# A change to a kernel

A Trainium2 kernel in raw Bass. Each change is traced through the code before it is run; then its result is given, and at the end why.

## The inputs

From the reference program:

~~~python
kernel_name = 'mk_conv_seq_d2_conv_nchw96_r4_490bd8'
~~~

The reference program's inputs, by name, type and shape:

~~~text
x: float32 [4, 24, 64, 64]
L0_conv_rpb_table: float32 [225, 3]
L0_conv_qkv_w: float32 [72, 24]
L0_conv_qkv_b: float32 [72]
L0_conv_proj_w: float32 [24, 24]
L0_conv_proj_b: float32 [24]
L0_conv_norm1_g: float32 [24]
L0_conv_norm1_b: float32 [24]
L0_conv_norm2_g: float32 [24]
L0_conv_norm2_b: float32 [24]
L0_conv_pin_w: float32 [126, 24]
L0_conv_dw_w: float32 [126, 1, 3, 3]
L0_conv_pout_w: float32 [24, 63]
L1_conv_w1: float32 [24, 24]
L1_conv_b1: float32 [24]
L1_conv_g1: float32 [24]
L1_conv_be1: float32 [24]
L1_conv_m1: float32 [24]
L1_conv_v1: float32 [24]
L1_conv_wg: float32 [48, 48]
L1_conv_bg: float32 [48]
L1_conv_gg: float32 [48]
L1_conv_beg: float32 [48]
L1_conv_mg: float32 [48]
L1_conv_vg: float32 [48]
L1_conv_w2: float32 [24, 48]
L1_conv_b2: float32 [24]
L1_conv_g2: float32 [24]
L1_conv_be2: float32 [24]
L1_conv_m2: float32 [24]
L1_conv_v2: float32 [24]
L1_conv_wf1: float32 [96, 24]
L1_conv_bf1: float32 [96]
L1_conv_wf2: float32 [24, 96]
L1_conv_bf2: float32 [24]
~~~

## The kernel

This version passes the check below. Parts that the changes do not touch are left out, as marked.

~~~python
from contextlib import ExitStack
import concourse.bass as bass
from concourse import mybir
F32 = mybir.dt.float32
F32R = mybir.dt.float32r
ALU = mybir.AluOpType
ACT = mybir.ActivationFunctionType
AX = mybir.AxisListType
B, C, H, W = 4, 24, 64, 64
NT = H * W
WS, SHIFT = 8, 4
NH, HD = 3, 8
HID = 63
BC = B * C
G2 = 2 * C
F4 = 4 * C
CH = 512
NCH = NT // CH
WT = WS * WS
NREG = 4
KX = BC + 1 + NREG
TOK = CH // 128
GR = TOK * B
TAP_RUNS = (((0, 0, 3), (3, 3, 2)), ((0, 6, 3), (3, 5, 1)))
TA, TB = 5, 4
MASKED = -100.0
LN_EPS, BN_EPS = 1e-5, 1e-5
PACK = {
# ... lines 29 to 40 left out
PACK_W = _at
PACK_LOADS = (0, PACK_AT["rpb"], PACK_AT["wproj"], PACK_W)
(V_N1G, V_N1B, V_B1, V_G1, V_BE1, V_M1, V_V1, V_B2, V_G2, V_BE2, V_M2, V_V2, V_BF2, V_BNEPS) = range(14)
PAD = 128
PLANES4, PLANES5 = (((m + 1) * WS - SHIFT) * W * C // NT for m in (4, 5))
PLACES = (((0, 0), (0, 1)), ((0, 2), (1, 2)), ((1, 1), (1, 0)))
VW = 2 * 2 * HD + 2
def build(nc, xw, xt, feat, pack, out):
    scratch = nc.dram_tensor("scratch", [B, PAD + C * NT + PAD], F32, kind="Internal").ap()
    with ExitStack() as ctx:
        def sb(stack, name, shape, dt=F32):
            return stack.enter_context(nc.sbuf_tensor(name, shape, dt))
        def sem(name):
            return ctx.enter_context(nc.semaphore(name))
        psum = ctx.enter_context(nc.psum_tensor("psum", [128, 8 * 512], F32))
        def bank(n, cols=512):
            return psum[:, 512 * n:512 * n + cols]
        pk = sb(ctx, "pk", [128, PACK_W])
        x1 = sb(ctx, "x1", [BC, H, W])
        small = sb(ctx, "small", [128, 16])
        wca = sb(ctx, "wca", [C * TA, 128])
        wcb = sb(ctx, "wcb", [C * TB, 128])
        sta = sb(ctx, "sta", [C * TA, 2, NT])
        stb = sb(ctx, "stb", [C * TB, 2, NT])
        def wt(name, c0=0, c1=None):
            r, c = PACK[name]
            a = PACK_AT[name]
            return pk[0:r, a + c0:a + (c if c1 is None else c1)]
        def vec(n):
            return wt("vecs", n, n + 1)
        wf1r = sb(ctx, "wf1r", [BC, 2, B * F4], F32R)
        stacked = [sta[0:BC, 0, :], stb[0:BC, 0, :]]
        att = ExitStack()
        xin = sb(att, "xin", [KX, NT])
        xtok = sb(att, "xtok", [128, NCH, GR * C])
        biasr = sb(att, "biasr", [128, 2, 2, NH * WT], F32R)
        posr = sb(att, "posr", [128, 128], F32R)
        cen = sb(att, "cen", [128, 2, GR, C])
        cen2 = sb(att, "cen2", [128, 2, GR, C])
# ... lines 80 to 89 left out
        stq = sb(att, "stq", [128, 2, 2, WS, 128])
# ... lines 91 to 100 left out
        late = ExitStack()
# ... lines 102 to 108 left out
        xj = sb(late, "xj", [BC, 2, CH])
        gg = sb(late, "gg", [BC, 2, 2, CH])
        x3 = sb(late, "x3", [BC, 2, CH])
        x3r = sb(late, "x3r", [BC, 2, 2, CH], F32R)
        gf = sb(late, "gf", [128, 2, 3, CH])
        yo = sb(late, "yo", [BC, 2, CH])
        late.close()
        first_x_in, x_in, channels_in, rows_in = (sem(n) for n in ("first_x_in", "x_in", "channels_in", "rows_in"))
        first_in, bias_in, weights_in = sem("first_in"), sem("bias_in"), sem("weights_in")
        zeroed = sem("zeroed")
        bias_high, bias_ready = sem("bias_high"), sem("bias_ready")
        roots_ready, folding, folded = sem("roots_ready"), sem("folding"), sem("folded")
        shift_made, shift_ready = sem("shift_made"), sem("shift_ready")
        sum_ready, cen_ready, sqr_ready, ssq_ready, var_ready, rstd_ready, xhat_ready, xs_turned, xs_ready = (
# ... lines 123 to 132 left out
        y_stored = [sem(f"y_stored{par}") for par in range(2)]
# ... lines 134 to 137 left out
        rz_ready, ot_ready, out_turned, mt_ready, projected, x1s_ready, x1_ready = (
            sem(n) for n in ("rz_ready", "ot_ready", "out_turned", "mt_ready", "projected", "x1s_ready", "x1_ready"))
        bordered = sem("bordered")
        pads_in, stack_in, edged = sem("pads_in"), [sem(f"stack_in{j}") for j in range(2)], sem("edged")
        conv_made, gelu_ready, gated_ready = sem("conv_made"), sem("gelu_ready"), sem("gated_ready")
        pout_made, x2_ready, w1_made, h_ready = sem("pout_made"), sem("x2_ready"), sem("w1_made"), sem("h_ready")
        h_doubled = sem("h_doubled")
        wf1_high, x3_sum, x3_high = sem("wf1_high"), sem("x3_sum"), sem("x3_high")
        hpart_ready, hmin_ready = sem("hpart_ready"), sem("hmin_ready")
        near_ready, xj_ready, wg_made, gg_ready = (
            sem(n) for n in ("near_ready", "xj_ready", "wg_made", "gg_ready"))
        w2_made, x3_ready, wf1_made, gf_ready, wf2_made, yo_ready = (
            sem(n) for n in ("w2_made", "x3_ready", "wf1_made", "gf_ready", "wf2_made", "yo_ready"))
        xj_in = [sem(f"xj_in{par}") for par in range(2)]
        stored = [sem(f"stored{par}") for par in range(2)]
        S1, T1, S2, T2, SG, TG, BF = 0, 1, 2, 3, 4, 5, 6
        R1, R2, RG, ROOT = 9, 10, 11, 12
        def col(n, rows=BC):
            return small[0:rows, n:n + 1]
        def wait(eng, s, count):
            if isinstance(count, int) and count <= 0:
                return
            eng.wait_ge(s, count)
        def chunk(buf, n):
            return buf[:, bass.ts(n, CH)]
        def keys_of(i, par):
            base = kmv[:, par, 0, i, :]
            dst = bass.AP(base.tensor, base.offset, [
                base.ap[0], [2 * NH * WT, WS // 2], [NH * WT + (NH - 1 - 2 * i) * WT, 2], [1, WT]])
            return dst, bank(7).rearrange("p (w e t) -> p w e t", e=2, t=WT)
        def gain_of(m):
            if isinstance(m, int) and m == NCH - 1:
                return xhat[:, :, :].rearrange("p k (b c) -> p (k b) c", c=C)
            return gained[:, :, :]
        def shift_of(par):
            shift = wt("shift2").unsqueeze(1).unsqueeze(1).to_broadcast([128, TOK, B, C])
            return (ytok[:, par].rearrange("p b (k c) -> p k b c", c=C),
                    cen2[:, par].rearrange("p (k b) c -> p k b c", b=B), shift)
        RUNS = tuple((stack, k, t, n) for stack, runs in zip((sta, stb), TAP_RUNS) for k, t, n in runs)
        def y_count(m):
            return 16 * (m // 2 + 2)
        def load_copies(queue, b, runs, c0, c1):
            for stack, k, t, n in runs:
                src = scratch[b]
                off = PAD + (t // 3 - 1) * W + t % 3 - 1 + c0 * NT
                src = bass.AP(src.tensor, src.offset + off, [[NT, c1 - c0], [1, n], [1, NT]])
                queue.dma_start(stack[C * k + n * c0:C * k + n * c1, b % 2, :], src).then_inc(stack_in[b % 2], 16)
        def stack_count(b):
            return 16 * len(RUNS) * (b // 2 + 1 + 2 * (b % 2 == 0))
        block = ctx.enter_context(nc.Block())
        @block.sync
        def _(sp):
            tokens = xtok[:, :, :].rearrange("p m n -> p (m n)")
            two = 2 * GR * C
            p0, p1, p2, p3 = PACK_LOADS
            sp.dma_start(tokens[:, 0:two], xt[:, 0:two]).then_inc(first_x_in, 16)
            sp.dma_start(pk[:, p0:p1], pack[:, p0:p1]).then_inc(first_in, 16)
            sp.dma_start(xin[BC:KX, :], feat).then_inc(rows_in, 16)
            sp.dma_start(pk[:, p1:p2], pack[:, p1:p2]).then_inc(bias_in, 16)
            sp.dma_start(tokens[:, two:], xt[:, two:]).then_inc(x_in, 16)
            sp.dma_start(pk[:, p2:p3], pack[:, p2:p3]).then_inc(weights_in, 16)
            sp.dma_start(xin[0:BC, :], xw).then_inc(channels_in, 16)
            sp.dma_start(bass.AP(scratch.tensor, 0, [[2 * PAD + C * NT, B], [PAD + C * NT, 2], [1, PAD]]),
                         feat[0:1, 0:2 * B * PAD].rearrange("o (b e n) -> (o b) e n", b=B, e=2))\
                .then_inc(pads_in, 16)
            def store_y(m, par):
                if isinstance(m, int) and m == NCH - 1:
                    sp.wait_ge(last_y, 1)
                else:
                    sp.wait_ge(y_ready, m + 1)
                at = (8 * m - SHIFT) * W
                parts = [(slice(0, 128), at, y_stored[par])]
                if isinstance(m, int) and m == 0:
                    parts = [(slice(0, 64), NT + at, wrap_stored), (slice(64, 128), 0, y_stored[par])]
                for own, token, done in parts:
                    if done is not wrap_stored and len(parts) > 1:
                        sp.wait_ge(wrap_stored, 16)
                    count = TOK * (own.stop - own.start)
                    dst = scratch[:, PAD:PAD + C * NT].rearrange("b (t c) -> b t c", c=C)[:, bass.ds(token, count), :]
# ... lines 217 to 223 left out
            for m in (4, 5):
                sp.wait_ge(y_stored[m % 2], y_count(m))
            load_copies(sp, 0, RUNS, PLANES4, PLANES5)
            store_y(6, 0)
            store_y(7, 1)
            for m in (6, 7):
                sp.wait_ge(y_stored[m % 2], y_count(m))
            load_copies(sp, 0, RUNS[:2], PLANES5, C)
            for b in range(1, B):
                if b >= 2:
                    sp.wait_ge(conv_made, NCH * (b - 1))
                load_copies(sp, b, RUNS, 0, C)
            out_rows = out.rearrange("b c h w -> (b c) (h w)")
            def place_xj(c):
                sp.wait_ge(xj_ready, c + 1)
                for p in range(2):
                    own, other = slice(G2 * p, G2 * p + G2), slice(G2 * (1 - p), G2 * (1 - p) + G2)
                    sp.dma_start(chunk(stacked[p], c)[other], xj[own, c % 2, :]).then_inc(xj_in[c % 2], 16)
            place_xj(1)
            for c in range(NCH):
                if c + 2 < NCH:
                    place_xj(c + 2)
                sp.wait_ge(yo_ready, c + 1)
                sp.dma_start(out_rows[:, c * CH:(c + 1) * CH], yo[:, c % 2, :]).then_inc(stored[c % 2], 16)
            for par in range(2):
                sp.wait_ge(stored[par], 16 * NCH // 2)
        @block.gpsimd
        def _(pool):
            g = nc.gpsimd
            g.memset(stq[:], 0.0)
            g.memset(power[:], -0.5).then_inc(y_stored[0], 16)
            g.memset(mt[:], 1.0).then_inc(y_stored[1], 16)
            g.memset(val[:], 0.0).then_inc(zeroed, 1)
            pool.wait_ge(zeroed, 1)
            blocks = val[:, :, :, :, :, :].rearrange("k a t p n c -> k (a t p n) c")
            for x in range(2):
                l = g.memset(blocks[64 * x:64 * x + 64, :, 2 * 2 * HD + x:2 * 2 * HD + x + 1], 1.0)
            l.then_inc(zeroed, 1)
            pool.wait_ge(zeroed, 2)
            def root(k, n, varied, done):
                pool.wait_ge(varied, n)
                g.tensor_tensor(rstd[:, k, :], var[:, k, :], power[:, :], ALU.pow).then_inc(done, 1)
            def with_gain(m, par):
                pool.wait_ge(cen2_ready, m + 1)
                g.tensor_tensor(gained[:, :, :], cen2[:, par],
                                wt("gain2").unsqueeze(1).to_broadcast([128, GR, C]), ALU.mult)\
                    .then_inc(gained_ready, 1)
            def second_norm(i, par):
                m = 2 * i + par
                with_gain(m, par)
                if not (isinstance(m, int) and m >= 6):
                    root(1, m + 1, var2_ready, rstd2_ready)
                pool.wait_ge(norm2_ready, m + 1)
                pool.wait_ge(y_stored[par], 16 * (i + 1))
                g.tensor_tensor(*shift_of(par), ALU.add).then_inc(y_ready, 1)
            def keep_x1(m, par):
                pool.wait_ge(x1s_ready, m + 1)
                r0 = 8 * m - SHIFT
                if isinstance(m, int) and m == 0:
                    g.tensor_copy(x1[:, H - SHIFT:H, :], x1s[:, par, 0:SHIFT])
                    g.tensor_copy(x1[:, 0:8 - SHIFT, :], x1s[:, par, SHIFT:8]).then_inc(x1_ready, 1)
                else:
                    g.tensor_copy(x1[:, bass.ds(r0, 8), :], x1s[:, par]).then_inc(x1_ready, 1)
            pool.wait_ge(weights_in, 16)
            def step(i, par, first=True, before=True, second=True):
                m = 2 * i + par
                if first:
                    root(0, m + 3, var_ready, rstd_ready)
                if second:
                    second_norm(i - 1, par)
                if before:
                    keep_x1(m - 1, 1 - par)
# ... lines 296 to 303 left out
            keep_x1(7, 1)
            def sub_near(i, par):
                c = 2 * i + par
                pool.wait_ge(near_ready, 2 * (c + 1))
                if isinstance(c, int) and c == 2:
                    pool.wait_ge(wg_made, 2)
                else:
                    wait(pool, xj_in[par], 32 * (i - 1 + par))
                g.tensor_tensor(xj[:, par, :], chunk(stacked[0], c), near[:, par].rearrange("p r w -> p (r w)"),
                                ALU.subtract).then_inc(xj_ready, 1)
            sub_near(0, 1)
            sub_near(1, 0)
            sub_near(1, 1)
            with pool.Fori(2, 4) as i:
                for par in range(2):
                    sub_near(i, par)
        @block.tensor
        def _(pe):
            mm = nc.tensor.matmul
            def make_qk(m, par):
                pe.wait_ge(xs_ready, m + 1)
                wait(pe, rows_ready, m + 1)
                wait(pe, x1s_ready, m - 2)
                mm(bank(6), wt("wq"), xs[:, par, :], start=True, stop=True).then_inc(q_made, 1)
                mm(bank(7), wt("wk"), xs[:, par, :], start=True, stop=True).then_inc(k_made, 1)
            def make_v(m, par):
                for odd, (free, made) in enumerate(((stq_ready, v0_made), (kmv_ready, v1_made))):
                    pe.wait_ge(free, m + 1)
                    for w in range(WS // 2):
                        t0 = (2 * w + odd) * WT
                        l = mm(bank(6 + odd)[0:WT, BC * w:BC * w + BC], xs[:, par, t0:t0 + WT], wt("wv"),
                               start=True, stop=True)
                    l.then_inc(made, 1)
            def turn_xhat(m):
                pe.wait_ge(xhat_ready, m + 1)
                for k in range(TOK):
                    l = nc.tensor.transpose(bank(7)[0:BC, 128 * k:128 * k + 128], xhat[:, k, :], wt("eye"))
                l.then_inc(xs_turned, 1)
            def turn_x1(m, par):
                pe.wait_ge(x1s_ready, m + 1)
                rows = x1s[:, par].rearrange("b r w -> b (r w)").rearrange("b (p k) -> b k p", k=TOK)
                for k in range(TOK):
                    l = nc.tensor.transpose(bank(7)[:, BC * k:BC * k + BC], rows[:, k, :],
                                            wt("eye", 0, BC)[0:BC])
                l.then_inc(x1_turned, 1)
# ... lines 349 to 361 left out
            def turn(t, w0):
                pe.wait_ge(diff_ready, 2 * (t + 1))
                wait(pe, probs_ready, t)
                for p in range(2):
                    for k in range(3):
                        at = 384 * p + 128 * k
                        l = nc.tensor.transpose(psum[:, 1024 + at:1024 + at + 128],
                                                diff[:, (w0 // 2) % 2, p, 128 * k:128 * k + 128], wt("eye"))
                l.then_inc(turned, 1)
# ... lines 371 to 384 left out
            def turn_out(m, par):
                pe.wait_ge(ot_ready, 2 * m + 2)
                flat = ot[:, par].rearrange("k a n c -> k (a n c)")
                for k in range(4):
                    l = nc.tensor.transpose(bank(6)[0:BC, 128 * k:128 * k + 128], flat[:, BC * k:BC * k + BC],
                                            wt("eye"))
                l.then_inc(out_turned, 1)
            def project(m):
                pe.wait_ge(mt_ready, m + 1)
                src = mt[:, :].rearrange("k (t j q) -> k j t q", j=2, q=WT)
                dst = bank(6)[0:BC].rearrange("k (t e q) -> k e t q", e=2, q=WT)
                for e in range(2):
                    for j in range(2):
                        at = BC * (2 * e + j)
                        l = mm(dst[:, e], wt("wproj", at, at + BC), src[:, j], start=(j == 0), stop=(j == 1))
                l.then_inc(projected, 1)
            def attend(m, par, coming=True, after=True, before=True, second=True):
                for l in range(4):
                    t = 4 * m + l
                    if after or l < 3:
                        turn(t + 1, (2 * l + 2) % WS)
                    if after or l < 2:
                        for e in range(2):
                            if l < 2:
                                scores(m, 2 * l + 4 + e, par)
                            else:
                                scores(m + 1, 2 * l - 4 + e, 1 - par)
                    if l == 0 and after:
                        make_qk(m + 1, 1 - par)
                    if l == 1 and after:
                        make_v(m + 1, 1 - par)
                    if l == 2:
                        pe.wait_ge(val_ready, m + 2 if after else m + 1)
                        if before:
                            turn_out(m - 1, 1 - par)
                        if second:
                            turn_x1(m - 2, par)
                    if l == 3:
                        if before:
                            project(m - 1)
                        if coming:
                            if second:
                                pe.wait_ge(cen2_ready, m - 1)
                            turn_xhat(m + 2)
                    mix(m, l, par)
# ... lines 430 to 459 left out
            def gated_out(n):
                pe.wait_ge(gated_ready, (B - 1) * NCH + n + 1)
                wait(pe, x2_ready, n - 1)
                for p in range(2):
                    l = mm(bank(4 + n % 2)[0:BC], wt("pout", BC * p, BC * p + BC), chunk(gated[:, p, :], n),
                           start=(p == 0), stop=(p == 1))
                l.then_inc(pout_made, 1)
            def first_product(n):
                pe.wait_ge(x2_ready, n + 1)
                wait(pe, h_doubled, n - 1)
                mm(bank(6 + n % 2)[0:BC], wt("w1"), chunk(x2, n), start=True, stop=True).then_inc(w1_made, 1)
            for b in range(B):
                pe.wait_ge(edged, b + 1)
# ... lines 473 to 485 left out
            def grapher_in_first():
                for p in range(2):
                    mm(bank(p)[0:BC], wt("wgh", BC * p, BC * p + BC), chunk(stacked[0], 0), start=True, stop=False)
                pe.wait_ge(xj_ready, 1)
                for p in range(2):
                    mm(bank(p)[0:BC], wt("wgx", BC * p, BC * p + BC), xj[:, 0, :], start=False, stop=True)\
                        .then_inc(wg_made, 1)
            def grapher_in(i, par):
                pe.wait_ge(xj_in[par], 32 * (i + par))
                wait(pe, gg_ready, 2 * (2 * i + par))
                for p in range(2):
                    mm(bank(p)[0:BC], wt("wg", BC * p, BC * p + BC), chunk(stacked[p], 2 * i + par),
                       start=True, stop=True).then_inc(wg_made, 1)
            def grapher_out(c, par):
                wait(pe, x3_ready, c)
                for p in range(2):
                    pe.wait_ge(gg_ready, 2 * c + p + 1)
                    l = mm(bank(2)[0:BC], wt("w2", BC * p, BC * p + BC), gg[:, par, p, :],
                           start=(p == 0), stop=(p == 1))
                l.then_inc(w2_made, 1)
            def mlp_in(c, par):
                pe.wait_ge(x3_ready, c + 1)
                wait(pe, gf_ready, 3 * c)
                for f in range(3):
                    for n, (part, x_part) in enumerate(((0, 0), (1, 0), (0, 1))):
                        l = mm(bank(3 + f), wf1r[:, part, 128 * f:128 * f + 128], x3r[:, par, x_part, :],
                               start=(n == 0), stop=(n == 2))
                    l.then_inc(wf1_made, 1)
            def mlp_out(c, par):
                wait(pe, yo_ready, c)
                for f in range(3):
                    pe.wait_ge(gf_ready, 3 * c + f + 1)
                    l = mm(bank(6)[0:BC], wt("wf2", BC * f, BC * f + BC), gf[:, par, f, :],
                           start=(f == 0), stop=(f == 2))
                l.then_inc(wf2_made, 1)
            for f in range(3):
                l = mm(bank(3)[:, f:f + 1], wt("wf1", 128 * f, 128 * f + 128), col(T2), start=True, stop=True)
            l.then_inc(shift_made, 1)
            grapher_in_first()
            pe.wait_ge(h_doubled, NCH)
            grapher_out(0, 0)
            grapher_in(0, 1)
            mlp_in(0, 0)
            with pe.Fori(0, 3) as i:
                for u in range(2):
                    c = 2 * i + 1 + u
                    par = (1 + u) % 2
                    grapher_out(c, par)
                    mlp_out(c - 1, 1 - par)
                    grapher_in(i + 1, u)
                    mlp_in(c, par)
            grapher_out(7, 1)
            mlp_out(6, 0)
            mlp_in(7, 1)
            mlp_out(7, 1)
        @block.scalar
        def _(act):
            a = nc.scalar.activation
            def square(k, m, par, centred, done):
                act.wait_ge(centred, m + 1)
                if k == 0:
                    wait(act, ssq_ready, m)
                a(sqr[:, k], (cen2 if k else cen)[:, par], ACT.Square).then_inc(done, 1)
            def take_xs(m, par):
                act.wait_ge(xs_turned, m + 1)
                wait(act, v1_made, m - 1)
                a(xs[0:BC, par, :], bank(7)[0:BC], ACT.Identity, bias=vec(V_N1B), scale=vec(V_N1G))\
                    .then_inc(xs_ready, 1)
# ... lines 554 to 569 left out
            def take_v(m, par):
                wait(act, mixed, 4 * (m - 1))
                act.wait_ge(v0_made, m + 1)
                act.wait_ge(v1_made, m + 1)
                for k, halves in enumerate(PLACES):
                    for x, (odd, i) in enumerate(halves):
                        v = bank(6 + odd)[0:WT, 0:4 * BC].rearrange("k (x j c) -> k x j c", j=2, c=C)
                        dst = val[64 * x:64 * x + 64, par, :, :, k, 0:4 * HD]\
                            .rearrange("k t p (j c) -> k (t p) j c", j=2)[:, :, :, HD * x:HD * x + HD]
                        l = a(dst, v[:, :, :, HD * i:HD * i + HD], ACT.Copy)
                l.then_inc(val_ready, 1)
            def take_out(m):
                act.wait_ge(out_turned, m + 1)
                wait(act, projected, m)
                a(mt[0:BC, :], bank(6)[0:BC], ACT.Copy).then_inc(mt_ready, 1)
            def exps(t, pp):
                act.wait_ge(turned, t + 1)
                wait(act, mixed, t - 1)
                a(pt[:, pp, :], psum[:, 1024:1024 + 768], ACT.Exp).then_inc(probs_ready, 1)
            def attend(m, par, coming=True, after=True, before=True, second=True):
                for l in range(4):
                    if after or l < 3:
                        exps(4 * m + l + 1, (l + 1) % 2)
                    if l == 0 and after:
                        take_qk(m + 1, 1 - par)
                    if l == 1:
                        if coming:
                            square(0, m + 2, par, cen_ready, sqr_ready)
                        if after:
                            take_v(m + 1, 1 - par)
                    if l == 2 and before:
                        take_out(m - 1)
                    if l == 3:
                        if second:
                            square(1, m - 2, par, cen2_ready, sqr2_ready)
                        if coming:
                            take_xs(m + 2, par)
                    if l == 3 and not after:
                        act.wait_ge(pads_in, 16)
                        for n in (3, 4):
                            act.wait_ge(y_stored[n % 2], y_count(n))
                        load_copies(act, 0, RUNS, 0, PLANES4)
# ... lines 612 to 618 left out
            a(col(R2), vec(V_V2), ACT.Sqrt, bias=vec(V_BNEPS))
            a(col(RG), wt("vecs_g", 4, 5), ACT.Sqrt, bias=vec(V_BNEPS)).then_inc(roots_ready, 1)
            take_xs(0, 0)
            act.wait_ge(zeroed, 2)
# ... lines 623 to 640 left out
            for m in (6, 7):
                act.wait_ge(y_stored[m % 2], y_count(m))
            load_copies(act, 0, RUNS[2:], PLANES5, C)
            def normed(n):
                act.wait_ge(w1_made, n + 1)
                for x, done in zip(stacked, (h_ready, h_doubled)):
                    a(chunk(x, n), bank(6 + n % 2)[0:BC], ACT.Identity, bias=col(T1), scale=col(S1)).then_inc(done, 1)
            act.wait_ge(folded, 1)
            for u in range(B * NCH):
                act.wait_ge(conv_made, u + 1)
                wait(act, gated_ready, u - 3)
                a(gel[:, u % 4, :], bank(u % 4)[0:64], ACT.Gelu).then_inc(gelu_ready, 1)
                c = u - (B - 1) * NCH
                if c >= 2:
                    normed(c - 2)
            normed(NCH - 2)
            normed(NCH - 1)
            def gelu_g(c, par):
                wait(act, w2_made, c - 1)
                for p in range(2):
                    act.wait_ge(wg_made, 2 * c + p + 1)
                    a(gg[:, par, p, :], bank(p)[0:BC], ACT.Gelu, bias=col(TG), scale=col(SG)).then_inc(gg_ready, 1)
            def gelu_f(c, par):
                wait(act, wf2_made, c - 1)
                for f in range(3):
                    act.wait_ge(wf1_made, 3 * c + f + 1)
                    a(gf[:, par, f, :], bank(3 + f), ACT.Gelu, bias=small[:, BF + f:BF + f + 1]).then_inc(gf_ready, 1)
            gelu_g(0, 0)
            act.wait_ge(shift_ready, 1)
            def gelus(i):
                for u in range(2):
                    gelu_g(2 * i + u + 1, 1 - u)
                    gelu_f(2 * i + u, u)
# ... lines 674 to 680 left out
        def _(dve):
# ... lines 682 to 701 left out
            def variance(k, m):
                squared_, summed, done = ((sqr_ready, ssq_ready, var_ready), (sqr2_ready, ssq2_ready, var2_ready))[k]
                dve.wait_ge(squared_, m + 1)
                v.tensor_reduce(squares[:, k, :], sqr[:, k], AX.X, ALU.add).then_inc(summed, 1)
                dve.wait_ge(summed, m + 1)
                v.tensor_scalar(var[:, k, :], squares[:, k, :], 1.0 / C, LN_EPS, ALU.mult, ALU.add).then_inc(done, 1)
# ... lines 708 to 725 left out
                def by_head(w):
                    return bank(w % 2, 2 * NH * WT).rearrange("p (g k) -> p g k", k=WT)
# ... lines 728 to 765 left out
            def copy_rows(m, par):
                wait(dve, v1_made, m - 1)
                v.tensor_copy(xs[BC:KX, par, :], chunk(xin[BC:KX], m)).then_inc(rows_ready, 1)
            def attend(m, par, coming=True, after=True, before=True, second=True):
                def ahead(l):
                    if after or l < 2:
                        subtract_max(m if l < 2 else m + 1, (2 * l + 4) % WS)
                ahead(0)
                if not after:
                    normalise(1, m - 3, 1 - par)
                if before:
                    divide(m - 1, 1, 1 - par)
                if coming:
                    centre(0, m + 2, par)
                ahead(1)
                if coming:
                    variance(0, m + 2)
                    copy_rows(m + 2, par)
                ahead(2)
                divide(m, 0, par)
                if coming:
                    normalise(0, m + 2, par)
                if second:
                    centre(1, m - 2, par)
                ahead(3)
                if second:
                    variance(1, m - 2)
                if before:
                    residual(m - 1, 1 - par)
                if not after:
                    divide(m, 1, par)
                if second and not (isinstance(m, int) and after):
                    normalise(1, m - 2, par)
# ... lines 799 to 832 left out
            dve.wait_ge(roots_ready, 1)
            v.reciprocal(small[0:BC, R1:RG + 1], small[0:BC, R1:RG + 1]).then_inc(folding, 1)
            dve.wait_ge(folding, 1)
            norms = ((S1, R1, vec(V_G1), vec(V_B1), vec(V_M1), vec(V_BE1), T1),
# ... lines 837 to 839 left out
                v.tensor_tensor(col(s), col(r), gain, ALU.mult)
                l = v.tensor_tensor(col(t), b0, mean, ALU.subtract)
            l.then_inc(folding, 1)
            dve.wait_ge(folding, 2)
            for s, r, gain, b0, mean, beta, t in norms:
                l = v.scalar_tensor_tensor(col(t), col(t), col(s), beta, ALU.mult, ALU.add)
            v.tensor_copy(wf1r[:, 0, :], wt("wf1")).then_inc(wf1_high, 1)
            dve.wait_ge(wf1_high, 1)
            v.tensor_tensor(wf1r[:, 1, :], wt("wf1"), wf1r[:, 0, :].bitcast(F32), ALU.subtract)
            v.tensor_tensor(wca[:, :], wt("pina"), wt("dwa"), ALU.mult)
            v.tensor_tensor(wcb[:, :], wt("pinb"), wt("dwb"), ALU.mult).then_inc(folded, 1)
            attend(1, 1, second=False)
            with dve.Fori(1, 3) as i:
                attend(2 * i, 0)
                attend(2 * i + 1, 1)
# ... lines 855 to 864 left out
                .then_inc(gained_ready, 1)
            variance(1, 7)
            normalise(1, 7, 1)
            dve.wait_ge(norm2_ready, NCH)
            dve.wait_ge(y_stored[1], y_count(5))
            v.tensor_tensor(*shift_of(1), ALU.add).then_inc(last_y, 1)
            def edges(b):
                j = b % 2
                dve.wait_ge(stack_in[j], stack_count(b))
                v.memset(sta[0:3 * C, j, 0:W], 0.0)
                v.memset(stb[0:3 * C, j, NT - W:NT], 0.0).then_inc(bordered, 1)
                dve.wait_ge(bordered, b + 1)
                for n, (stack, rows) in enumerate(((sta, C * TA), (stb, C * TB))):
                    image = stack[:, j].rearrange("k (h w) -> k h w", w=W)
                    for side, w in enumerate((0, W - 1)):
                        l = v.tensor_scalar(image[:, :, w:w + 1], image[:, :, w:w + 1],
                                            wt("edge", 2 * n + side, 2 * n + side + 1)[0:rows], None, ALU.mult)
                l.then_inc(edged, 1)
            def row_minima(n):
                v.tensor_reduce(wmin[:, 8 * n:8 * n + 8, :],
                                chunk(stacked[0], n).rearrange("p (r x q) -> p r q x", q=2, x=W // 2), AX.X, ALU.min)
            def parity_minima(n):
                dve.wait_ge(h_ready, n + 1)
                here = chunk(stacked[0], n)
                part = hmin if n == 0 else hpart[:, n % 2]
                v.tensor_reduce(part[:, :, :], here.rearrange("p (r q w) -> p q w r", q=2, w=W), AX.X, ALU.min)\
                    .then_inc(hpart_ready, 1)
                if n < NCH - 3:
                    row_minima(n)
                if n:
                    dve.wait_ge(hpart_ready, n + 1)
                    v.tensor_tensor(hmin[:, :, :], hmin[:, :, :], hpart[:, n % 2], ALU.min).then_inc(hmin_ready, 1)
                    dve.wait_ge(hmin_ready, n)
            def nearest(c, par):
                wait(dve, xj_ready, c - 1)
                for q in range(2):
                    wm = wmin[:, bass.ts(c, 8), :].rearrange("p (r q) x -> p q r x", q=2)[:, q]
                    v.tensor_tensor(near[:, par].rearrange("p (r q) (w x) -> p q r w x", q=2, x=2)[:, q],
                                    hmin[:, q, :].rearrange("p (w x) -> p w x", x=2).unsqueeze(1)
                                    .to_broadcast([BC, 4, W // 2, 2]),
                                    wm.unsqueeze(2).to_broadcast([BC, 4, W // 2, 2]), ALU.min)\
                        .then_inc(near_ready, 1)
            def second_residual(n):
                dve.wait_ge(pout_made, n + 1)
                if n == 0:
                    dve.wait_ge(x1_ready, NCH)
                v.tensor_tensor(chunk(x2, n), bank(4 + n % 2)[0:BC],
                                x1[:, 8 * n:8 * n + 8, :].rearrange("p r w -> p (r w)"), ALU.add)\
                    .then_inc(x2_ready, 1)
            edges(0)
            for b in range(B):
                for c in range(NCH):
# ... lines 917 to 930 left out
            nearest(0, 0)
            dve.wait_ge(near_ready, 2)
            v.tensor_tensor(xj[:, 0, :], chunk(stacked[0], 0), near[:, 0].rearrange("p r w -> p (r w)"),
                            ALU.subtract).then_inc(xj_ready, 1)
            nearest(1, 1)
            for n in range(NCH - 3, NCH):
                row_minima(n)
            dve.wait_ge(shift_made, 1)
            v.tensor_tensor(small[:, BF:BF + 3], bank(3)[:, 0:3], wt("bf1"), ALU.add).then_inc(shift_ready, 1)
            def add_shortcut(c, par):
                dve.wait_ge(w2_made, c + 1)
                v.scalar_tensor_tensor(x3[:, par, :], bank(2)[0:BC], col(S2), chunk(x2, c), ALU.mult, ALU.add)\
                    .then_inc(x3_sum, 1)
                dve.wait_ge(x3_sum, c + 1)
                wait(dve, wf1_made, 3 * (c - 1))
                v.tensor_copy(x3r[:, par, 0, :], x3[:, par, :]).then_inc(x3_high, 1)
                dve.wait_ge(x3_high, c + 1)
                v.tensor_tensor(x3r[:, par, 1, :], x3[:, par, :], x3r[:, par, 0, :].bitcast(F32), ALU.subtract)\
                    .then_inc(x3_ready, 1)
            def finish(i, par):
                dve.wait_ge(wf2_made, 2 * i + par + 1)
                wait(dve, stored[par], 16 * i)
                v.tensor_scalar(yo[:, par, :], bank(6)[0:BC], vec(V_BF2), None, ALU.add).then_inc(yo_ready, 1)
            add_shortcut(0, 0)
            def two_chunks(i):
                for u in range(2):
                    c, par = 2 * i + 1 + u, 1 - u
                    nearest(c + 1, 1 - par)
                    add_shortcut(c, par)
                    finish(i, u)
            two_chunks(0)
            with dve.Fori(1, 3) as i:
                two_chunks(i)
            add_shortcut(7, 1)
            finish(3, 0)
            finish(3, 1)
    return nc
def lay_out(a):
    import numpy as np
    f = np.float32
    img, half = np.arange(B), np.arange(2)
    def blocks(w, rows=None, cols=None):
        o, n = w.shape
        m = np.zeros((B * n, B * o), f)
        for b in range(B):
            m[n * b:n * b + n, o * b:o * b + o] = w.T
        return m
    def stack_rows(n):
        return [(slice(C * k + j, C * (k + count), count), t + j)
                for k, t, count in TAP_RUNS[n] for j in range(count)]
# ... lines 981 to 1026 left out
    p["posi"][:] = np.tile(np.eye(WT, dtype=f), (2, 2))
# ... lines 1028 to 1031 left out
    for n, name in enumerate(per_channel):
        p["vecs"][:, n] = np.tile(a[name], B)
    p["gain2"][:], p["shift2"][:] = a["L0_conv_norm2_g"], a["L0_conv_norm2_b"]
    p["vecs"][:, V_BNEPS] = BN_EPS
    for n, name in enumerate(["bg", "gg", "beg", "mg", "vg"]):
        p["vecs_g"][:, n] = np.tile(a["L1_conv_" + name], 2)
    p["bf1"][:] = np.tile(a["L1_conv_bf1"], B).reshape(3, 128).T
    pin, taps = a["L0_conv_pin_w"], a["L0_conv_dw_w"].reshape(2 * HID, 9)
    for part in range(2):
# ... lines 1041 to 1056 left out
def kernel(**inputs):
    import numpy as np
    import concourse.bacc as bacc
    from concourse.bass_utils import run_bass_kernel_spmd
    arrays = lay_out({name: np.asarray(value) for name, value in inputs.items()})
    nc = bacc.Bacc("TRN2", target_bir_lowering=False, num_devices=1)
    args = [nc.dram_tensor(n, v.shape, F32, kind="ExternalInput").ap() for n, v in arrays.items()]
    out = nc.dram_tensor("out", (B, C, H, W), F32, kind="ExternalOutput").ap()
    build(nc, *args, out)
    return run_bass_kernel_spmd(nc, [arrays], core_ids=[0]).results[0]["out"]
~~~

## The check

Each version is built for the chip and then run in the instruction-level simulator with its race detector on. The run must end, and the outputs must be finite and agree with the reference within bounds. A version can fail by a data race, a semaphore race, a deadlock, NaN or inf, wrong values, a read of memory that it has not written, or a refusal by the build. The simulator fills memory that was never written with NaN and refuses most reads of bytes that still belong to an earlier tile.

## Change 1, to the kernel above

~~~diff
--- before.py
+++ after.py
@@ -56,7 +56,6 @@
         def bank(n, cols=512):
             return psum[:, 512 * n:512 * n + cols]
         pk = sb(ctx, "pk", [128, PACK_W])
-        x1 = sb(ctx, "x1", [BC, H, W])
         small = sb(ctx, "small", [128, 16])
         wca = sb(ctx, "wca", [C * TA, 128])
         wcb = sb(ctx, "wcb", [C * TB, 128])
@@ -68,8 +67,9 @@
             return pk[0:r, a + c0:a + (c if c1 is None else c1)]
         def vec(n):
             return wt("vecs", n, n + 1)
-        wf1r = sb(ctx, "wf1r", [BC, 2, B * F4], F32R)
         stacked = [sta[0:BC, 0, :], stb[0:BC, 0, :]]
+        until_x2 = ExitStack()
+        x1 = sb(until_x2, "x1", [BC, H, W])
         att = ExitStack()
         xin = sb(att, "xin", [KX, NT])
         xtok = sb(att, "xtok", [128, NCH, GR * C])
@@ -112,7 +112,15 @@
         x3r = sb(late, "x3r", [BC, 2, 2, CH], F32R)
         gf = sb(late, "gf", [128, 2, 3, CH])
         yo = sb(late, "yo", [BC, 2, CH])
+        wf1r = sb(late, "wf1r", [BC, 2, B * F4], F32R)
+        wf2r = sb(late, "wf2r", [128, 2, 3 * BC], F32R)
+        w2r = sb(late, "w2r", [BC, 2, 2 * BC], F32R)
         late.close()
+        until_x2.close()
+        hidden = ExitStack()
+        ggr = sb(hidden, "ggr", [BC, 2, 2, 2, CH], F32R)
+        gfr = sb(hidden, "gfr", [128, 2, 3, 2, CH], F32R)
+        hidden.close()
         first_x_in, x_in, channels_in, rows_in = (sem(n) for n in ("first_x_in", "x_in", "channels_in", "rows_in"))
         first_in, bias_in, weights_in = sem("first_in"), sem("bias_in"), sem("weights_in")
         zeroed = sem("zeroed")
@@ -142,12 +150,13 @@
         conv_made, gelu_ready, gated_ready = sem("conv_made"), sem("gelu_ready"), sem("gated_ready")
         pout_made, x2_ready, w1_made, h_ready = sem("pout_made"), sem("x2_ready"), sem("w1_made"), sem("h_ready")
         h_doubled = sem("h_doubled")
-        wf1_high, x3_sum, x3_high = sem("wf1_high"), sem("x3_sum"), sem("x3_high")
+        gg_full, gg_high, gf_full, gf_high = (sem(n) for n in ("gg_full", "gg_high", "gf_full", "gf_high"))
+        weights_high, x3_sum, x3_high = sem("weights_high"), sem("x3_sum"), sem("x3_high")
         hpart_ready, hmin_ready = sem("hpart_ready"), sem("hmin_ready")
-        near_ready, xj_ready, wg_made, gg_ready = (
-            sem(n) for n in ("near_ready", "xj_ready", "wg_made", "gg_ready"))
-        w2_made, x3_ready, wf1_made, gf_ready, wf2_made, yo_ready = (
-            sem(n) for n in ("w2_made", "x3_ready", "wf1_made", "gf_ready", "wf2_made", "yo_ready"))
+        near_ready, xj_ready, wg_made = sem("near_ready"), sem("xj_ready"), sem("wg_made")
+        gg_low = [sem(f"gg_low{p}") for p in range(2)]
+        w2_made, x3_ready, wf1_made, gf_low, wf2_made, yo_ready = (
+            sem(n) for n in ("w2_made", "x3_ready", "wf1_made", "gf_low", "wf2_made", "yo_ready"))
         xj_in = [sem(f"xj_in{par}") for par in range(2)]
         stored = [sem(f"stored{par}") for par in range(2)]
         S1, T1, S2, T2, SG, TG, BF = 0, 1, 2, 3, 4, 5, 6
@@ -246,11 +255,12 @@
                 sp.wait_ge(yo_ready, c + 1)
                 sp.dma_start(out_rows[:, c * CH:(c + 1) * CH], yo[:, c % 2, :]).then_inc(stored[c % 2], 16)
             for par in range(2):
-                sp.wait_ge(stored[par], 16 * NCH // 2)
+                sp.wait_ge(stored[par], 16 * (NCH // 2 + 1))
         @block.gpsimd
         def _(pool):
             g = nc.gpsimd
-            g.memset(stq[:], 0.0)
+            for par in range(2):
+                g.memset(stq[:, par], 0.0).then_inc(stored[par], 16)
             g.memset(power[:], -0.5).then_inc(y_stored[0], 16)
             g.memset(mt[:], 1.0).then_inc(y_stored[1], 16)
             g.memset(val[:], 0.0).then_inc(zeroed, 1)
@@ -311,12 +321,22 @@
                     wait(pool, xj_in[par], 32 * (i - 1 + par))
                 g.tensor_tensor(xj[:, par, :], chunk(stacked[0], c), near[:, par].rearrange("p r w -> p (r w)"),
                                 ALU.subtract).then_inc(xj_ready, 1)
+            def low_g(c, par):
+                pool.wait_ge(gg_high, 2 * c + 2)
+                g.tensor_tensor(ggr[:, par, 1, 1, :], gg[:, par, 1, :], ggr[:, par, 1, 0, :].bitcast(F32),
+                                ALU.subtract).then_inc(gg_low[1], 1)
             sub_near(0, 1)
+            low_g(0, 0)
             sub_near(1, 0)
+            low_g(1, 1)
             sub_near(1, 1)
+            low_g(2, 0)
             with pool.Fori(2, 4) as i:
-                for par in range(2):
-                    sub_near(i, par)
+                sub_near(i, 0)
+                low_g(2 * i - 1, 1)
+                sub_near(i, 1)
+                low_g(2 * i, 0)
+            low_g(7, 1)
         @block.tensor
         def _(pe):
             mm = nc.tensor.matmul
@@ -492,31 +512,34 @@
                         .then_inc(wg_made, 1)
             def grapher_in(i, par):
                 pe.wait_ge(xj_in[par], 32 * (i + par))
-                wait(pe, gg_ready, 2 * (2 * i + par))
+                wait(pe, gg_full, 2 * (2 * i + par))
                 for p in range(2):
                     mm(bank(p)[0:BC], wt("wg", BC * p, BC * p + BC), chunk(stacked[p], 2 * i + par),
                        start=True, stop=True).then_inc(wg_made, 1)
+            PARTS = ((0, 0), (1, 0), (0, 1))
             def grapher_out(c, par):
                 wait(pe, x3_ready, c)
                 for p in range(2):
-                    pe.wait_ge(gg_ready, 2 * c + p + 1)
-                    l = mm(bank(2)[0:BC], wt("w2", BC * p, BC * p + BC), gg[:, par, p, :],
-                           start=(p == 0), stop=(p == 1))
+                    pe.wait_ge(gg_low[p], c + 1)
+                    for n, (part, g_part) in enumerate(PARTS):
+                        l = mm(bank(2)[0:BC], w2r[:, part, BC * p:BC * p + BC], ggr[:, par, p, g_part, :],
+                               start=(p == 0 and n == 0), stop=(p == 1 and n == 2))
                 l.then_inc(w2_made, 1)
             def mlp_in(c, par):
                 pe.wait_ge(x3_ready, c + 1)
-                wait(pe, gf_ready, 3 * c)
+                wait(pe, gf_full, 3 * c)
                 for f in range(3):
-                    for n, (part, x_part) in enumerate(((0, 0), (1, 0), (0, 1))):
+                    for n, (part, x_part) in enumerate(PARTS):
                         l = mm(bank(3 + f), wf1r[:, part, 128 * f:128 * f + 128], x3r[:, par, x_part, :],
                                start=(n == 0), stop=(n == 2))
                     l.then_inc(wf1_made, 1)
             def mlp_out(c, par):
                 wait(pe, yo_ready, c)
                 for f in range(3):
-                    pe.wait_ge(gf_ready, 3 * c + f + 1)
-                    l = mm(bank(6)[0:BC], wt("wf2", BC * f, BC * f + BC), gf[:, par, f, :],
-                           start=(f == 0), stop=(f == 2))
+                    pe.wait_ge(gf_low, 3 * c + f + 1)
+                    for n, (part, g_part) in enumerate(PARTS):
+                        l = mm(bank(6)[0:BC], wf2r[:, part, BC * f:BC * f + BC], gfr[:, par, f, g_part, :],
+                               start=(f == 0 and n == 0), stop=(f == 2 and n == 2))
                 l.then_inc(wf2_made, 1)
             for f in range(3):
                 l = mm(bank(3)[:, f:f + 1], wt("wf1", 128 * f, 128 * f + 128), col(T2), start=True, stop=True)
@@ -526,17 +549,22 @@
             grapher_out(0, 0)
             grapher_in(0, 1)
             mlp_in(0, 0)
-            with pe.Fori(0, 3) as i:
-                for u in range(2):
-                    c = 2 * i + 1 + u
-                    par = (1 + u) % 2
-                    grapher_out(c, par)
-                    mlp_out(c - 1, 1 - par)
-                    grapher_in(i + 1, u)
-                    mlp_in(c, par)
+            def chunk_step(i, u, before=True):
+                c, par = 2 * i + 1 + u, 1 - u
+                grapher_out(c, par)
+                grapher_in(i + 1, u)
+                if before:
+                    mlp_out(c - 2, par)
+                mlp_in(c, par)
+            chunk_step(0, 0, before=False)
+            chunk_step(0, 1)
+            with pe.Fori(1, 3) as i:
+                chunk_step(i, 0)
+                chunk_step(i, 1)
             grapher_out(7, 1)
+            mlp_out(5, 1)
+            mlp_in(7, 1)
             mlp_out(6, 0)
-            mlp_in(7, 1)
             mlp_out(7, 1)
         @block.scalar
         def _(act):
@@ -659,12 +687,18 @@
                 wait(act, w2_made, c - 1)
                 for p in range(2):
                     act.wait_ge(wg_made, 2 * c + p + 1)
-                    a(gg[:, par, p, :], bank(p)[0:BC], ACT.Gelu, bias=col(TG), scale=col(SG)).then_inc(gg_ready, 1)
+                    a(gg[:, par, p, :], bank(p)[0:BC], ACT.Gelu, bias=col(TG), scale=col(SG)).then_inc(gg_full, 1)
+                for p in range(2):
+                    act.wait_ge(gg_full, 2 * c + p + 1)
+                    a(ggr[:, par, p, 0, :], gg[:, par, p, :], ACT.Copy).then_inc(gg_high, 1)
             def gelu_f(c, par):
                 wait(act, wf2_made, c - 1)
                 for f in range(3):
                     act.wait_ge(wf1_made, 3 * c + f + 1)
-                    a(gf[:, par, f, :], bank(3 + f), ACT.Gelu, bias=small[:, BF + f:BF + f + 1]).then_inc(gf_ready, 1)
+                    a(gf[:, par, f, :], bank(3 + f), ACT.Gelu, bias=small[:, BF + f:BF + f + 1]).then_inc(gf_full, 1)
+                for f in range(3):
+                    act.wait_ge(gf_full, 3 * c + f + 1)
+                    a(gfr[:, par, f, 0, :], gf[:, par, f, :], ACT.Copy).then_inc(gf_high, 1)
             gelu_g(0, 0)
             act.wait_ge(shift_ready, 1)
             def gelus(i):
@@ -843,9 +877,6 @@
             dve.wait_ge(folding, 2)
             for s, r, gain, b0, mean, beta, t in norms:
                 l = v.scalar_tensor_tensor(col(t), col(t), col(s), beta, ALU.mult, ALU.add)
-            v.tensor_copy(wf1r[:, 0, :], wt("wf1")).then_inc(wf1_high, 1)
-            dve.wait_ge(wf1_high, 1)
-            v.tensor_tensor(wf1r[:, 1, :], wt("wf1"), wf1r[:, 0, :].bitcast(F32), ALU.subtract)
             v.tensor_tensor(wca[:, :], wt("pina"), wt("dwa"), ALU.mult)
             v.tensor_tensor(wcb[:, :], wt("pinb"), wt("dwb"), ALU.mult).then_inc(folded, 1)
             attend(1, 1, second=False)
@@ -868,6 +899,16 @@
             dve.wait_ge(norm2_ready, NCH)
             dve.wait_ge(y_stored[1], y_count(5))
             v.tensor_tensor(*shift_of(1), ALU.add).then_inc(last_y, 1)
+            for m in (6, 7):
+                dve.wait_ge(y_stored[m % 2], y_count(m))
+            dve.wait_ge(x1_ready, NCH)
+            split = ((wf1r, "wf1"), (wf2r, "wf2"), (w2r, "w2"))
+            for parts, name in split:
+                l = v.tensor_copy(parts[:, 0, :], wt(name))
+            l.then_inc(weights_high, 1)
+            dve.wait_ge(weights_high, 1)
+            for parts, name in split:
+                v.tensor_tensor(parts[:, 1, :], wt(name), parts[:, 0, :].bitcast(F32), ALU.subtract)
             def edges(b):
                 j = b % 2
                 dve.wait_ge(stack_in[j], stack_count(b))
@@ -906,8 +947,6 @@
                         .then_inc(near_ready, 1)
             def second_residual(n):
                 dve.wait_ge(pout_made, n + 1)
-                if n == 0:
-                    dve.wait_ge(x1_ready, NCH)
                 v.tensor_tensor(chunk(x2, n), bank(4 + n % 2)[0:BC],
                                 x1[:, 8 * n:8 * n + 8, :].rearrange("p r w -> p (r w)"), ALU.add)\
                     .then_inc(x2_ready, 1)
@@ -949,19 +988,37 @@
                     .then_inc(x3_ready, 1)
             def finish(i, par):
                 dve.wait_ge(wf2_made, 2 * i + par + 1)
-                wait(dve, stored[par], 16 * i)
+                dve.wait_ge(stored[par], 16 * (i + 1))
                 v.tensor_scalar(yo[:, par, :], bank(6)[0:BC], vec(V_BF2), None, ALU.add).then_inc(yo_ready, 1)
+            def low_g(c, par):
+                dve.wait_ge(gg_high, 2 * c + 1)
+                v.tensor_tensor(ggr[:, par, 0, 1, :], gg[:, par, 0, :], ggr[:, par, 0, 0, :].bitcast(F32),
+                                ALU.subtract).then_inc(gg_low[0], 1)
+            def low_f(c, par):
+                for f in range(3):
+                    dve.wait_ge(gf_high, 3 * c + f + 1)
+                    v.tensor_tensor(gfr[:, par, f, 1, :], gf[:, par, f, :], gfr[:, par, f, 0, :].bitcast(F32),
+                                    ALU.subtract).then_inc(gf_low, 1)
+            def chunk_step(i, u, before=True):
+                c, par = 2 * i + 1 + u, 1 - u
+                nearest(c + 1, 1 - par)
+                low_g(c, par)
+                add_shortcut(c, par)
+                low_f(c - 1, 1 - par)
+                if before:
+                    finish(i if u else i - 1, par)
+            low_g(0, 0)
             add_shortcut(0, 0)
-            def two_chunks(i):
-                for u in range(2):
-                    c, par = 2 * i + 1 + u, 1 - u
-                    nearest(c + 1, 1 - par)
-                    add_shortcut(c, par)
-                    finish(i, u)
-            two_chunks(0)
+            chunk_step(0, 0, before=False)
+            chunk_step(0, 1)
             with dve.Fori(1, 3) as i:
-                two_chunks(i)
+                chunk_step(i, 0)
+                chunk_step(i, 1)
+            low_g(7, 1)
             add_shortcut(7, 1)
+            low_f(6, 0)
+            finish(2, 1)
+            low_f(7, 1)
             finish(3, 0)
             finish(3, 1)
     return nc
~~~

### Trace

1. The hunks, in order.
 - `x1` moves out of the permanent space onto a new stack `until_x2`, opened before `att`. `wf1r` moves to the end of `late`.
 - `wf2r` and `w2r` join `late`. `hidden` (`ggr`, `gfr`) is laid over the space freed by closing `late` and `until_x2`.
 - Semaphores: `gg_full`, `gg_high`, `gf_full`, `gf_high`, `gg_low[0..1]`, `gf_low` and `weights_high` replace `gg_ready`, `gf_ready` and `wf1_high`.
 - Sync: the final `stored` wait becomes 80. Pool: the `stq` memset is split, each half adding 16 to `stored[par]`.
 - Pool: `low_g` for p = 1 is interleaved with `sub_near`.
 - PE: `grapher_out` and `mlp_out` take three F32R products. The chunk loop is reordered, with `mlp_out` one chunk later.
 - ACT: copies into `ggr` and `gfr`. DVE: weight splits move after the y stores; `low_g`, `low_f` and a reordered `chunk_step` are added; `finish` waits 16·(i+1).

2. Space at `hidden`. `x1` is 64·64·4 = 16384 B per partition. `ggr` is 2·2·2·512·4 = 16384 B and `gfr` is 2·3·2·512·4 = 24576 B. If allocation follows stack order, `ggr` covers `x1` and `gfr` covers the first 24 KiB after it. The first allocations of `late` are in lines left out, so what `gfr` shares cannot be settled here.

3. Can `ggr` be written while `x1` is still read? The last read of `x1` is `second_residual(7)`. `first_product(7)` waits `x2_ready` 8 and makes `w1_made` 8. ACT passes `normed(NCH - 1)`, which waits for that, before `gelu_g(0, 0)`. The chain closes this.

4. The split weights. DVE waits `y_stored` at `y_count(6)` = `y_count(7)` = 16·5 = 80. Each semaphore gets 16 from a memset and 16 from each of four stores, so 80 is the full count. `x1_ready` 8 follows. These are the ends of the attention work, so old `att` bytes are no longer in use as far as the printed lines show. Shapes: wf1 [96, 384], wf2 [128, 288], w2 [96, 192] match the new tensors. PE first reads `w2r` after `gg_low[0]`, a later DVE increment, and `wf1r` after `x3_ready`. Closed.

5. `stored[par]`: memset 16, then four stores of 16, total 80 = 16·(4+1). `finish(0, par)` waits 16, so the first store, which needs `yo_ready`, cannot precede the memset's increment. `finish(3, par)` waits 64 = 16 + 3·16. No two sources can meet one wait.

6. Reuse of `gg` and `ggr`: `gelu_g(c)` waits `w2_made` ≥ c−1, which is `grapher_out(c−2)` complete, itself behind both `gg_low`. For `gfr`, `gelu_f(c)` waits `wf2_made` ≥ c−1, which is `mlp_out(c−2)`. Parities agree.
 Pool's new operands are in SBUF only, so the Trainium skill's PSUM page, which bars GpSimd from PSUM, is not offended.

7. The new PE order by hand. Before the steps: `grapher_in_first` (chunk 0), `grapher_out(0)`, `grapher_in(0, 1)` (chunk 1), `mlp_in(0)`.
 - `chunk_step(0, 0, before=False)`: `grapher_out(1)`, `grapher_in(1, 0)` (chunk 2), `mlp_in(1)`.
 - `chunk_step(0, 1)`: `grapher_out(2)`, `grapher_in(1, 1)` (chunk 3), `mlp_out(0, 0)`, `mlp_in(2)`.
 - Middle, i = 1, u = 0: `grapher_out(3)`, chunk 4, `mlp_out(1)`, `mlp_in(3)`.
 - Last, i = 2, u = 1: `grapher_out(6)`, chunk 7, `mlp_out(4)`, `mlp_in(6)`; then the tail.

8. Up to `grapher_out(2)`, do DVE, Pool and ACT feed it? DVE: `nearest(1)`, `low_g(0)`, `add_shortcut(0)`, `nearest(2)`, `low_g(1)`, `add_shortcut(1)`, `low_f(0)`, `nearest(3)`, `low_g(2)`. Pool: `sub_near` 1, `low_g` 0, `sub_near` 2, `low_g` 1, `sub_near` 3, `low_g` 2. ACT: g0, g1, then f0, g2 from `gelus(0)`.
 Pool's `sub_near(1, 1)` needs `near_ready` 8, after `low_f(0)`, which needs f0, which needs `mlp_in(0)`: already issued. `sub_near(1, 1)` also waits `xj_in[1]` ≥ 32·(1−1+1) = 32, which `place_xj(1)` gives. No cycle here.

9. Does `grapher_in(1, 1)` get its data? It executes `pe.wait_ge(xj_in[par], 32 * (i + par))` = 32·(1+1) = 64 on `xj_in[1]`. In the printed lines only `place_xj` raises that semaphore, 2·16 = 32 per chunk of that parity. `place_xj(1)` brings 32 and `place_xj(3)` brings 64. So PE waits for `place_xj(3)`.

10. When does Sync issue `place_xj(3)`? Its lines are untouched: `place_xj(1)`, then for c = 0: `place_xj(c + 2)` = `place_xj(2)`, then `sp.wait_ge(yo_ready, c + 1)` with the count 1, then the store. Only at c = 1 does `place_xj(3)` follow. So `place_xj(3)` is behind `yo_ready` ≥ 1.

11. Who raises `yo_ready` first? DVE's `finish(0, 0)`, called at the end of its `chunk_step(0, 1)`, after `dve.wait_ge(wf2_made, 2 * i + par + 1)` = 1. `wf2_made` is incremented only by `mlp_out`. The first is `mlp_out(0, 0)` in PE's `chunk_step(0, 1)`, placed after `grapher_in(1, 1)`.
 The cycle is: PE at `xj_in[1]` ≥ 64 → Sync `place_xj(3)` → `yo_ready` ≥ 1 → DVE `finish(0, 0)` → `wf2_made` ≥ 1 → PE `mlp_out(0, 0)`, behind the stalled wait on the same in-order PE stream.

12. Could the old code have had the same cycle? There the first loop trip ran `grapher_out(1)`, `mlp_out(0)`, chunk 2, and chunk 3 came only after `mlp_out(1)`. `yo_ready` 1 was therefore reachable before the wait for 64. Moving `mlp_out` behind `grapher_in`, and one chunk later, makes the cycle. Nothing in the Sync hunk moves the placing earlier: it changes only the final count.

13. Weighing. Steps 3 to 6 close, and the layout under `gfr` stays unsettled because of lines left out. The F32R output of Pool is an operand for which the Trainium skill states no rule. The cycle of steps 9 to 11 depends on no timing: each link is a printed wait, and it occurs on the third chunk of the last stage. The forecast is that Sync, PE and DVE stop there, with the others starving behind them.

Verdict before the run: it deadlocks (chance of passing: 3 in 100).

### Result

The version deadlocked.

~~~text
DeadlockException: Deadlock detected!
simulate(): machine quiescent with 6 timeline(s) still parked — deadlock:
  Core 0: DVE waits for PE, PE waits for SP, SP waits for DVE.
  The program has branches, so an instruction said to be still to come may never run.
  Core 0: DVE is stuck at I-3232 (EventSemaphore, just before kernel.py:992): wf2_made (Sem192) is 0 and must be >= 1. PE I-1496 (Matmult, kernel.py:541) would add 1, but comes 11 instructions after I-1482, where PE is stuck; 5 more instructions would add to it.
  Core 0: PE is stuck at I-1482 (EventSemaphore, just before kernel.py:517): xj_in1 (Sem195) is 32 and must be >= 64. SP I-144 (DMACopy, kernel.py:250) would add 16, but comes 1 instruction after I-142, where SP is stuck; 5 more instructions would add to it.
  Core 0: SP is stuck at I-142 (DMACopy, kernel.py:256): yo_ready (Sem193) is 0 and must be >= 1. DVE I-3233 (TensorScalarPtr, kernel.py:992) would add 1, but comes 1 instruction after I-3232, where DVE is stuck; 5 more instructions would add to it.
  Core 0: PL is stuck at I-3421 (FusedRegOps, just before kernel.py:322): near_ready (Sem183) is 8 and must be >= 10. DVE I-3244 (TensorTensor, kernel.py:943) would add 1, but comes 6 instructions after I-3232, where DVE is stuck; 3 more instructions would add to it.
  Core 0: ACT is stuck at I-2207 (Activation, kernel.py:690): wg_made (Sem185) is 6 and must be >= 7. PE I-1483 (Matmult, kernel.py:517) would add 1, but comes 1 instruction after I-1482, where PE is stuck; 5 more instructions would add to it.
~~~

## Trying a fix

Step 11 of the trace already found it: PE waits for `xj_in1` at 64 and has 32, SP waits for `yo_ready` at 1 and DVE waits for `wf2_made` at 1, both still 0. Sync's placements must lead its stores by three chunks, matching the later `mlp_out`.

~~~diff
--- before.py
+++ after.py
@@ -250,7 +250,8 @@
                     sp.dma_start(chunk(stacked[p], c)[other], xj[own, c % 2, :]).then_inc(xj_in[c % 2], 16)
             place_xj(1)
+            place_xj(2)
             for c in range(NCH):
-                if c + 2 < NCH:
-                    place_xj(c + 2)
+                if c + 3 < NCH:
+                    place_xj(c + 3)
                 sp.wait_ge(yo_ready, c + 1)
                 sp.dma_start(out_rows[:, c * CH:(c + 1) * CH], yo[:, c % 2, :]).then_inc(stored[c % 2], 16)
~~~

`place_xj(3)` now precedes the wait for `yo_ready` 1. In general chunk k is placed after `finish` of chunk k-4, whose `mlp_out` precedes `grapher_in` of chunk k. `nearest(k)` precedes `finish` of chunk k-3, so the earlier placement starves no store. Chunks 1 to 7 are still placed once, and `sub_near` still guards `xj`. The remaining risk is the F32R values or the unprinted layout under `gfr`, which the deadlock may have hidden. Chance of passing: 88 in 100.

The patched version passed the check.

The run confirms that the cycle is gone and shows no second fault in the simulator; the patched version was not run on a chip. The patch cures the fault and keeps the new PE order. For c up to 4, the store of chunk c is now issued behind `place_xj(c + 3)`, so behind `xj_ready` c+4. "must lead its stores by three chunks" is too strong: by the code, `mlp_out` ahead of `grapher_in` in PE's `chunk_step` would also break the cycle.

## Why change 1 failed

Each engine stream stops at an unmet wait, so no increment that a wait needs may depend on work issued behind that wait. The Trainium skill's page on debugging hangs lists an unsatisfiable set of semaphore waits as a cause of hangs, so a chip would hang too (not run). Before the change `mlp_out(0)` preceded `grapher_in` of chunk 3, so Sync could pass its first `yo_ready` wait.

The trace in hindsight. The forecast was right, and steps 9 to 11, which hold, decided it. Step 2 and the close of step 4 rested partly on left-out lines: what else lies under `gfr`, and the other `att` and `late` users. The patched version keeps that overlay and Pool's write to the F32R tensor `ggr` in `low_g`, so the simulator accepts both, which settles nothing for a chip.

To carry over. When one engine's stages are reordered into a deeper pipeline, list for each moved wait which increment meets it, and check that the other engines' issue order, here Sync's `place_xj` against its `yo_ready` wait, reaches that increment without work now placed behind the wait.
